# A change to a kernel

A Trainium2 kernel in Tile for eight cores. Each change is traced through the code before it is run; then its result is given, and at the end why.

## The inputs

From the reference program:

~~~python
kernel_name = 'mk_prb_d1_jaxref_r2_24aaca'
_drawn_inputs = setup_float32
def setup_float32(seed: int=0):
    np.random.seed(seed)
    _w = jnp.asarray
    def _L0_attn_setup():
        import jax, jax.numpy as jnp
        import numpy as np
        EMB = 512
        HEADS = 16
        HEAD_DIM = EMB // HEADS
        key = jax.random.key(0)
        ks = jax.random.split(key, 5)
        B, N = (2, 1024)
        x = jax.random.normal(ks[0], (B, N, EMB), dtype=jnp.float32)
        lim_qkv = 1.0 / np.sqrt(EMB)
        qkv_w = jax.random.uniform(ks[1], (3 * EMB, EMB), minval=-lim_qkv, maxval=lim_qkv, dtype=jnp.float32)
        qkv_b = jax.random.uniform(ks[2], (3 * EMB,), minval=-lim_qkv, maxval=lim_qkv, dtype=jnp.float32)
        proj_w = jax.random.uniform(ks[3], (EMB, EMB), minval=-lim_qkv, maxval=lim_qkv, dtype=jnp.float32)
        proj_b = jax.random.uniform(ks[4], (EMB,), minval=-lim_qkv, maxval=lim_qkv, dtype=jnp.float32)
        return {'x': x, 'qkv_w': qkv_w, 'qkv_b': qkv_b, 'proj_w': proj_w, 'proj_b': proj_b}
    _L0_attn_in = _L0_attn_setup()
    def _L0_ffn_setup():
        import jax, jax.numpy as jnp
        import numpy as np
        TOP_K = 2
        key = jax.random.key(0)
        ks = jax.random.split(key, 6)
        B, S, D, E = (8, 2048, 512, 8)
        s = 1.0 / np.sqrt(D)
        return {'x': jax.random.normal(ks[0], (B, S, D), dtype=jnp.float32), 'Wr': jax.random.normal(ks[1], (D, E), dtype=jnp.float32) * s, 'br': jnp.zeros((E,), dtype=jnp.float32), 'W1': jax.random.normal(ks[2], (E, D, D), dtype=jnp.float32) * s, 'b1': jnp.zeros((E, D), dtype=jnp.float32), 'W2': jax.random.normal(ks[3], (E, D, D), dtype=jnp.float32) * s, 'b2': jnp.zeros((E, D), dtype=jnp.float32)}
    _L0_ffn_in = _L0_ffn_setup()
    _d = {'L0_attn_x': _L0_attn_in['x'], 'L0_attn_qkv_w': _L0_attn_in['qkv_w'], 'L0_attn_qkv_b': _L0_attn_in['qkv_b'], 'L0_attn_proj_w': _L0_attn_in['proj_w'], 'L0_attn_proj_b': _L0_attn_in['proj_b'], 'L0_ffn_Wr': _L0_ffn_in['Wr'], 'L0_ffn_br': _L0_ffn_in['br'], 'L0_ffn_W1': _L0_ffn_in['W1'], 'L0_ffn_b1': _L0_ffn_in['b1'], 'L0_ffn_W2': _L0_ffn_in['W2'], 'L0_ffn_b2': _L0_ffn_in['b2']}
    _x0 = _d['L0_attn_x']
    _d['L0_attn_x'] = jax.random.normal(jax.random.fold_in(jax.random.key(0), 1), (4, 2048, 512), dtype=_x0.dtype)
    del _x0
    return _d
def setup_float32(seed=0):
    import zlib
    import numpy as np
    out = dict(_drawn_inputs(seed))
    spreads = {'L0_ffn_br': (0.0, 0.1), 'L0_ffn_b1': (0.0, 0.1), 'L0_ffn_b2': (0.0, 0.1)}
    factors = {'L0_attn_qkv_w': 3.531, 'L0_attn_qkv_b': 4.175, 'L0_attn_proj_b': 3.037}
    for name, (base, spread) in spreads.items():
        noise = np.random.default_rng([zlib.crc32(name.encode()), seed]).standard_normal(out[name].shape)
        drawn = base * np.exp(spread * noise) if base else spread * noise
        out[name] = jnp.asarray(drawn.astype(out[name].dtype))
    for name, factor in factors.items():
        out[name] = (out[name] * factor).astype(out[name].dtype)
    return out
def setup_inputs():
    return {k: jnp.asarray(v).astype(jnp.bfloat16) for k, v in setup_float32(0).items()}
~~~

## The kernel

This version passes the check below.

~~~python
import concourse.bass as bass
import concourse.tile as tile
from contextlib import ExitStack
from concourse import masks, mybir
F32 = mybir.dt.float32
BF16 = mybir.dt.bfloat16
I32 = mybir.dt.int32
U32 = mybir.dt.uint32
AF = mybir.ActivationFunctionType
ALU = mybir.AluOpType
AX = mybir.AxisListType
ACT = mybir.EngineType.Activation
PE = mybir.EngineType.PE
DVE = mybir.EngineType.DVE
SP = mybir.EngineType.SP
PSUM = bass.MemoryType.PSUM
D = 512
OWN = 1024
QC = 256
EPS = 1e-5
SCALE = 32 ** -0.5
GAMMA = 70.0
REC_MAX = 1e30
def input_shard_spec():
    return {"L0_attn_x": (("core_a", "core_b"), None, None)}
def kernel(tc: tile.TileContext, ins: dict, outs: list) -> None:
    nc = tc.nc
    ins = {k: v[tuple(slice(None) for _ in v.shape)] for k, v in ins.items()}
    x = ins["L0_attn_x"]
    qkv_w, qkv_b = ins["L0_attn_qkv_w"], ins["L0_attn_qkv_b"]
    proj_w, proj_b = ins["L0_attn_proj_w"], ins["L0_attn_proj_b"]
    Wr, br = ins["L0_ffn_Wr"], ins["L0_ffn_br"]
    W1, b1 = ins["L0_ffn_W1"], ins["L0_ffn_b1"]
    W2, b2 = ins["L0_ffn_W2"], ins["L0_ffn_b2"]
    out = outs[0][:, :, :].flatten_outer_dims()
    pid = nc.sync.partition_id()
    half = pid % 2
    base_own = nc.sync.snap(half * OWN)
    first = nc.s_assert_within(nc.sync.snap(6 - (pid - half)), 0, 6)
    partner = nc.s_assert_within(nc.sync.snap(pid + 1 - half * 2), 0, 7)
    with ExitStack() as st:
        st.enter_context(tc.manual_schedule(engines={PE, ACT, DVE, SP}))
        const = st.enter_context(tc.tile_pool(name="const", bufs=1))
        work = st.enter_context(tc.tile_pool(name="work", bufs=2))
        shp = st.enter_context(tc.tile_pool(name="shp", bufs=1))
        qp = st.enter_context(tc.tile_pool(name="qp", bufs=6))
        xt = [const.tile([128, 2, D], BF16, name=f"x{i}") for i in range(4)]
        def load_x(eng, i):
            src = x[0, bass.ds(base_own + i * 256, 256), :]
            eng.dma_start(out=xt[i][:], in_=src.rearrange("(t p) d -> p t d", p=128))
        qw_v = qkv_w.rearrange("(b p) d -> p b d", p=128)
        wraw = shp.tile([128, 12, D], BF16, name="wraw", offset=0)
        praw = shp.tile([128, 4, D], BF16, name="praw", offset=12 * 1024)
        nc.scalar.dma_start(out=wraw[:, 4, :], in_=qw_v[:, 4, :])
        for i in range(4):
            load_x(nc.sync, i)
        epst = const.tile([128, 1], F32, name="epst")
        nc.gpsimd.memset(epst[:], EPS)
        warm = const.tile([128, 1], F32, name="warm")
        nc.scalar.activation(warm[:], epst[:], AF.Sqrt)
        ident = const.tile([128, 128], BF16, name="ident")
        masks.make_identity(nc, ident[:])
        qb = const.tile([128, 12], BF16, name="qb")
        nc.scalar.dma_start(out=qb[:], in_=qkv_b.rearrange("(b p) -> p b", p=128))
        nc.scalar.dma_start(out=wraw[:, 0, :], in_=qw_v[:, 0, :])
        for b in (8, 9):
            nc.scalar.dma_start(out=wraw[:, b, :], in_=qw_v[:, b, :])
        x0r = const.tile([1, D], BF16, name="x0r")
        nc.sync.dma_start(out=x0r[:], in_=x[0, 0:1, :])
        x0c = const.tile([128, 4], BF16, name="x0c")
        nc.sync.dma_start(out=x0c[:], in_=x[0, 0, :].rearrange("(k p) -> p k", p=128))
        wr = const.tile([128, 4, 8], BF16, name="wr")
        nc.sync.dma_start(out=wr[:], in_=Wr.rearrange("(k p) e -> p k e", p=128))
        brr = const.tile([1, 8], BF16, name="brr")
        nc.sync.dma_start(out=brr[:], in_=br.unsqueeze(0))
        for g in range(1, 4):
            for part in range(3):
                if part < 2 or g > 1:
                    nc.sync.dma_start(out=wraw[:, part * 4 + g, :], in_=qw_v[:, part * 4 + g, :])
        nc.sync.dma_start(out=praw[:], in_=proj_w.rearrange("(b p) d -> p b d", p=128))
        onesb = const.tile([128, 128], BF16, name="onesb")
        nc.gpsimd.memset(onesb[:], 1.0)
        halves = const.tile([128, 32], BF16, name="halves")
        nc.gpsimd.memset(halves[:], 0.5)
        selr = const.tile([128, 128], BF16, name="selr")
        nc.gpsimd.memset(selr[:], 0.0)
        blk = const.tile([128, 128], BF16, name="blk")
        nc.gpsimd.memset(blk[:], 0.0)
        for j in range(4):
            nc.gpsimd.memset(selr[32 * j:32 * j + 1, :], 1.0)
            nc.gpsimd.memset(blk[32 * j:32 * j + 32, 32 * j:32 * j + 32], 1.0)
        sel3 = const.tile([4, 128], BF16, name="sel3")
        nc.gpsimd.memset(sel3[:], 1.0)
        nc.gpsimd.memset(sel3[0:2, :], 2.0)
        qbf = const.tile([128, 8], F32, name="qbf")
        steps = const.tile([128, 16], F32, name="steps")
        nc.gpsimd.memset(steps[:], 0.0)
        nc.gpsimd.memset(steps[:, 6:8], 1.0)
        pair = const.tile([128, 8], F32, name="pair")
        nc.sync.dma_start(out=pair[:], in_=steps[:, bass.ds(first, 8)])
        xnT = [const.tile([128, 4, 256], BF16, name=f"xnT{i}") for i in range(4)]
        xn, mvs, sds = {}, {}, {}
        st6s, rss, nms = {}, {}, {}
        def ln_stats(i):
            st6 = st6s[i] = lnp.tile([128, 2, 6], F32, name="st6")
            mvs[i] = lnp.tile([128, 2, 2], F32, name="mv")
            sds[i] = lnp.tile([128, 2], F32, name="sd")
        def ln_bn(i, t):
            nc.vector.bn_stats(st6s[i][:, t, :], xt[i][:, t, :])
        def ln_aggr(i):
            for t in range(2):
                nc.vector.bn_aggr(mvs[i][:, t, :], st6s[i][:, t, :])
        def ln_sqrt(i):
            nc.scalar.activation(sds[i][:], mvs[i][:, :, 1], AF.Sqrt, bias=epst[:])
        def ln_rs(i):
            rss[i] = lnp.tile([128, 2], F32, name="rs")
            nms[i] = lnp.tile([128, 2], F32, name="nm")
            nc.vector.reciprocal(rss[i][:], sds[i][:])
        def ln_apply(i):
            rs, nm = rss[i], nms[i]
            nc.vector.scalar_tensor_tensor(nm[:], mvs[i][:, :, 0], -1.0, rs[:], op0=ALU.mult, op1=ALU.mult)
            xn[i] = lnp.tile([128, 2, D], BF16, name="xn")
            nc.gpsimd.tensor_scalar(xn[i][:, 0, :], xt[i][:, 0, :], rs[:, 0:1], nm[:, 0:1], op0=ALU.mult, op1=ALU.add)
            nc.vector.tensor_scalar(xn[i][:, 1, :], xt[i][:, 1, :], rs[:, 1:2], nm[:, 1:2], op0=ALU.mult, op1=ALU.add)
        def transpose_pair(ps, i):
            for t in (1, 0):
                for k in range(4):
                    nc.tensor.transpose(ps[:, k, t * 128:t * 128 + 128], xn[i][:, t, k * 128:k * 128 + 128], ident[:])
            yield
            if i == 3:
                nc.scalar.copy(xnT[i][:, 0:2], ps[:, 0:2])
                nc.vector.tensor_copy(xnT[i][:, 2:4], ps[:, 2:4])
            else:
                nc.scalar.copy(xnT[i][:], ps)
        wT = const.tile([128, 12, 4, 128], BF16, name="wT")
        pT = const.tile([128, 4, D], BF16, name="pT")
        def w_transpose(ps, blks, cp):
            ps = ps.rearrange("p (j k c) -> p j k c", j=2, k=4)
            for j, b in enumerate(blks):
                for k in range(4):
                    nc.tensor.transpose(ps[:, j, k, :], wraw[:, b, k * 128:k * 128 + 128], ident[:])
            yield
            for j, b in enumerate(blks):
                cp(wT[:, b], ps[:, j])
        def p_transpose(ps, k0):
            ps = ps.rearrange("p (k c) -> p k c", k=2)
            for k in range(2):
                for b in range(4):
                    nc.tensor.transpose(ps[:, k, b * 128:b * 128 + 128], praw[:, b, (k0 + k) * 128:(k0 + k) * 128 + 128], ident[:])
            yield
            nc.vector.tensor_copy(pT[:, k0:k0 + 2, :], ps)
        QT, CR, sqq = {}, {}, {}
        KW = 1026
        KT = [const.tile([128, 2, KW], BF16, name=f"KT{g}") for g in range(4)]
        V = [const.tile([128, 2, 4, 2, 256], BF16, name=f"V{g}") for g in range(2)]
        kmx = [const.tile([128, 8], F32, name=f"kmx{g}") for g in range(4)]
        k2 = [const.tile([128, 1], F32, name=f"k2_{g}") for g in range(4)]
        sqk = {}
        def q_proj(ps, c, g):
            for k in range(4):
                nc.tensor.matmul(ps, wT[:, g, k, :], xnT[c][:, k, :], start=k == 0, stop=k == 3)
            yield
            QT[c, g] = qp.tile([128, QC], BF16, name="QT")
            nc.vector.tensor_scalar(QT[c, g][:], ps, qbf[:, g:g + 1], None, op0=ALU.add)
            sqq[c, g] = work.tile([128, QC], BF16, name="sqq", bufs=3)
            nc.vector.tensor_tensor(sqq[c, g][:], QT[c, g][:], QT[c, g][:], op=ALU.mult)
        def q_shift(ps, c, g):
            nc.tensor.matmul(ps, blk[:], sqq[c, g][:], start=True, stop=True)
            yield
            b = work.tile([128, QC], F32, name="qn")
            nc.vector.tensor_scalar(b[:], ps, k2[g][:], None, op0=ALU.mult)
            nc.vector.tensor_scalar(b[:].bitcast(I32), b[:].bitcast(I32), 1, None, op0=ALU.logical_shift_right)
            nc.vector.tensor_scalar(b[:].bitcast(I32), b[:].bitcast(I32), float(0x1FC00100), None, op0=ALU.add)
            CR[c, g] = qp.tile([128, QC], BF16, name="CR")
            nc.vector.tensor_scalar(CR[c, g][:], b[:], -1.01 / SCALE, GAMMA / SCALE, op0=ALU.mult, op1=ALU.add)
        def k_proj(ps, g, i, on_act=False):
            for k in range(4):
                nc.tensor.matmul(ps, wT[:, 4 + g, k, :], xnT[i][:, k, :], start=k == 0, stop=k == 3)
            yield
            dst = KT[g][:, i // 4, (i % 4) * 256:(i % 4) * 256 + 256]
            if on_act:
                nc.scalar.activation(dst, ps, AF.Identity, bias=qbf[:, 4 + g:5 + g])
            else:
                nc.vector.tensor_scalar(dst, ps, qbf[:, 4 + g:5 + g], None, op0=ALU.add)
            if not on_act:
                k_sq(g, i, nc.vector)
        def k_sq(g, i, eng):
            dst = KT[g][:, i // 4, (i % 4) * 256:(i % 4) * 256 + 256]
            sqk[g, i] = work.tile([128, 256], BF16, name="sqk", bufs=4)
            eng.tensor_tensor(sqk[g, i][:], dst, dst, op=ALU.mult)
        def k_norm(ps, g, i):
            nc.tensor.matmul(ps, blk[:], sqk[g, i][:], start=True, stop=True)
            yield
            nc.vector.tensor_reduce(kmx[g][:, i:i + 1], ps, op=ALU.max, axis=AX.X)
            if i == 3:
                nc.vector.tensor_reduce(kf(g, 0), kmx[g][:, 0:4], op=ALU.max, axis=AX.X)
        def kf(g, h):
            return KT[g][:, h, 1024:1026].bitcast(F32)
        rounds = []
        other = lambda buf: buf[:, bass.ds(partner, 1), :].rearrange("p o f -> p (o f)")
        def gather(src, name, n):
            rounds.append(name)
            buf = shp.tile([128, 8, n], BF16, name=name, offset=(16 + 17 * (len(rounds) % 2)) * 1024)
            with tc.collective(replica_groups=[list(range(8))], shared_outs=[buf[:]], sems=1) as cc:
                (recv,) = cc.sems
                inc = cc.remote_dma_broadcast_einops(buf[:], src, remote_sem=recv, repeat="R p f -> S p R f")
                cc.wait_inc(recv, inc, acquire=[buf[:]])
            return buf
        def k_share(g):
            nc.sync.dma_start(out=KT[g][:, 1, :], in_=other(gather(KT[g][:, 0, :], f"kb{g}", KW)))
        def v_share(r, gp=1):
            f = lambda h: V[gp][:, h, 2 * r:2 * r + 2].rearrange("p a b c -> p (a b c)")
            nc.sync.dma_start(out=f(1), in_=other(gather(f(0), f"vb{gp}{r}", 1024)))
        def k_max0():
            buf = const.tile([128, 8, 2], BF16, name="km0")
            with tc.collective(replica_groups=[list(range(8))], shared_outs=[buf[:]], sems=1) as cc:
                (recv,) = cc.sems
                inc = cc.remote_dma_broadcast_einops(buf[:], KT[0][:, 0, 1024:1026], remote_sem=recv, repeat="R p f -> S p R f")
                cc.wait_inc(recv, inc, acquire=[buf[:]])
            km = work.tile([128, 8], F32, name="km")
            nc.vector.scalar_tensor_tensor(km[:], buf[:].bitcast(F32).rearrange("p r o -> p (r o)"), SCALE * SCALE, pair[:],
                                           op0=ALU.mult, op1=ALU.mult)
            nc.vector.tensor_reduce(k2[0][:], km[:], op=ALU.max, axis=AX.X)
        def k_max(g):
            nc.vector.tensor_tensor(k2[g][:], kf(g, 0), kf(g, 1), op=ALU.max)
            nc.vector.tensor_scalar(k2[g][:], k2[g][:], SCALE * SCALE, None, op0=ALU.mult)
        def v_proj(ps, gp, i, on_act=False):
            ps = ps.rearrange("p (t c) -> p t c", t=2)
            w = wT[:, 8 + 2 * gp:10 + 2 * gp].rearrange("p g k c -> p k g c")
            for t in range(2):
                for k in range(4):
                    nc.tensor.matmul(ps[:, t, :].rearrange("p (g c) -> p g c", g=2), xnT[i][:, k, t * 128:t * 128 + 128], w[:, k],
                                     start=k == 0, stop=k == 3)
            yield
            (nc.scalar.copy if on_act else nc.vector.tensor_copy)(V[gp][:, i // 4, i % 4], ps)
        def v_bias(ps):
            for k in range(4):
                nc.tensor.matmul(ps[0:1, :], qb[:, 8 + k:9 + k], pT[:, k, :], start=k == 0, stop=k == 3)
            yield
            nc.vector.tensor_copy(bvr[:], ps[0:1, :])
            nc.sync.dma_start(out=brow[1:2, :], in_=bvr[:])
        def routing(ps):
            st6 = const.tile([1, 6], F32, name="r_st")
            mv = const.tile([1, 2], F32, name="r_mv")
            rs = const.tile([1, 1], F32, name="r_rs")
            nc.vector.bn_stats(st6[:], x0r[:])
            nc.vector.bn_aggr(mv[:], st6[:])
            nc.scalar.activation(rs[:], mv[:, 1:2], AF.Sqrt, bias=epst[0:1, :])
            nc.vector.reciprocal(rs[:], rs[:])
            for k in range(4):
                nc.tensor.matmul(ps[0:1, 0:8], x0c[:, k:k + 1], wr[:, k, :], start=k == 0, stop=k == 3)
            for k in range(4):
                nc.tensor.matmul(ps[0:1, 8:16], onesb[:, 0:1], wr[:, k, :], start=k == 0, stop=k == 3)
            yield
            d = const.tile([1, 16], F32, name="r_d")
            nc.vector.tensor_copy(d[:], ps[0:1, 0:16])
            t1 = const.tile([1, 8], F32, name="r_t1")
            nc.vector.tensor_scalar(t1[:], d[:, 8:16], mv[:, 0:1], None, op0=ALU.mult)
            nc.vector.tensor_tensor(t1[:], d[:, 0:8], t1[:], op=ALU.subtract)
            nc.vector.tensor_scalar(t1[:], t1[:], rs[:], None, op0=ALU.mult)
            sc = const.tile([1, 8], F32, name="r_sc")
            nc.vector.tensor_tensor(sc[:], t1[:], brr[:], op=ALU.add)
            mx = const.tile([1, 8], F32, name="r_mx")
            ix = const.tile([1, 8], U32, name="r_ix")
            nc.vector.max(mx[:], sc[:])
            nc.vector.max_index(ix[:], mx[:], sc[:])
            load_experts(ix)
        w1t = [const.tile([128, 4, D], BF16, name=f"w1_{e}") for e in range(2)]
        w2t = [const.tile([128, 4, D], BF16, name=f"w2_{e}") for e in range(2)]
        b1t = [const.tile([128, 4], BF16, name=f"b1_{e}") for e in range(2)]
        b1f = [const.tile([128, 4], F32, name=f"b1f_{e}") for e in range(2)]
        brow = const.tile([4, D], BF16, name="brow")
        bvr = const.tile([1, D], BF16, name="bvr")
        def load_experts(ix):
            nc.sync.dma_start(out=brow[0:1, :], in_=proj_b.unsqueeze(0))
            rr = [nc.sync.value_load(ix[0:1, e:e + 1], min_val=0, max_val=7) for e in range(2)]
            for e in range(2):
                nc.sync.dma_start(out=w1t[e][:], in_=W1[bass.ds(rr[e], 1), :, :].rearrange("o (k p) f -> p (o k) f", p=128))
                nc.sync.dma_start(out=b1t[e][:], in_=b1[bass.ds(rr[e], 1), :].rearrange("o (k p) -> p (o k)", p=128))
            for e in range(2):
                nc.sync.dma_start(out=w2t[e][:], in_=W2[bass.ds(rr[e], 1), :, :].rearrange("o (k p) f -> p (o k) f", p=128))
                nc.sync.dma_start(out=brow[2 + e:3 + e, :], in_=b2[bass.ds(rr[e], 1), :])
        HT = [const.tile([128, 2, 2, 4, 128], BF16, name=f"HT{c}") for c in range(4)]
        def ffn1(ps, e, h2, c):
            ps = ps.rearrange("p (h t q) -> p h t q", h=2, t=2)
            if h2 == 0 and c == 0:
                nc.vector.tensor_copy(b1f[e][:], b1t[e][:])
            for h in range(2):
                hb = 2 * h2 + h
                for k in range(4):
                    nc.tensor.matmul(ps[:, h].rearrange("p t q -> p (t q)"), w1t[e][:, k, hb * 128:hb * 128 + 128], xnT[c][:, k, :],
                                     start=k == 0, stop=k == 3)
            yield
            nc.vector.tensor_tensor(HT[c][:, :, e, 2 * h2:2 * h2 + 2, :].rearrange("p t h q -> p h t q"), ps,
                                    b1f[e][:, 2 * h2:2 * h2 + 2].unsqueeze(2).unsqueeze(3).broadcast_to([128, 2, 2, 128]), op=ALU.add)
        def gelu(c):
            sl = HT[c][:].rearrange("p a b c d -> p (a b c d)")
            nc.scalar.activation(sl, sl, AF.Gelu)
        def res(c, t):
            return HT[c][:, t].rearrange("p a b c -> p (a b c)").bitcast(F32)
        def ffn2(ps, c, t, part):
            if part == 0:
                nc.tensor.matmul(ps, sel3[:], brow[:], start=True, stop=False)
            for k in range(4):
                nc.tensor.matmul(ps, HT[c][:, t, part, k, :], w2t[part][:, k, :], start=False, stop=part == 1 and k == 3)
            yield
            if part == 1:
                nc.vector.scalar_tensor_tensor(res(c, t), ps, 0.5, xt[c][:, t, :], op0=ALU.mult, op1=ALU.add)
        OT = [const.tile([128, 4, QC], BF16, name=f"OT{c}") for c in range(4)]
        T2 = const.tile([128, QC], F32, name="T2")
        nc.gpsimd.memset(T2[:], 0.0)
        fl = const.tile([128, 2], F32, name="fl")
        Pt, PA, S = {}, {}, {}
        def qk(n, c, g, i):
            S[n] = [psS.tile([128, 2, 512], F32, name="S") for _ in range(2)]
            for j in range(4):
                sl = slice(32 * j, 32 * j + 32)
                nc.tensor.matmul(S[n][j // 2][:, j % 2, :].rearrange("p (b q) -> p b q", b=2), selr[sl, :],
                                 CR[c, g][sl, :].unsqueeze(1).broadcast_to([32, 2, QC]),
                                 start=True, stop=False, skip_group_check=True)
            for kb in range(2):
                for j in range(4):
                    sl = slice(32 * j, 32 * j + 32)
                    o = (i % 4) * 256 + kb * 128
                    nc.tensor.matmul(S[n][j // 2][:, j % 2, kb * 256:kb * 256 + 256], KT[g][sl, i // 4, o:o + 128],
                                     QT[c, g][sl, :], start=False, stop=True, skip_group_check=True)
        def expo(n):
            Pt[n] = pp.tile([128, 4, 2, QC], BF16, name="P")
            for h in range(2):
                nc.scalar.activation(Pt[n][:, 2 * h:2 * h + 2].rearrange("p j b q -> p j (b q)"), S[n][h][:], AF.Exp, scale=SCALE)
        def padd(n):
            PA[n] = pap.tile([128, 4, QC], BF16, name="PA")
            nc.vector.tensor_tensor(PA[n][:], Pt[n][:, :, 0, :], Pt[n][:, :, 1, :], op=ALU.add)
        def av(n, g, i, acc):
            for kb in range(2):
                for j in range(4):
                    nc.tensor.matmul(acc[32 * j:32 * j + 32, 0:256], V[g // 2][:, i // 4, i % 4, kb, (g % 2) * 128 + 32 * j:(g % 2) * 128 + 32 * j + 32],
                                     Pt[n][:, j, kb, :], start=i == 0 and kb == 0, stop=i == 7 and kb == 1, skip_group_check=True)
        def sums(n, i, acc):
            for j in range(4):
                nc.tensor.matmul(acc[32 * j:32 * j + 32, 256:512], halves[:], PA[n][:, j, :],
                                 start=False, stop=i == 7, skip_group_check=True)
        def attn_end(c, g, acc, last=False, check=True):
            asb = work.tile([128, 2, QC], F32, name="asb")
            rec = work.tile([128, QC], F32, name="rec")
            nc.vector.tensor_scalar(asb[:, 1, :], acc[:, 256:512], 1e-36, None, op0=ALU.max)
            nc.vector.tensor_copy(asb[:, 0, :], acc[:, 0:256])
            for h in range(2):
                sl = slice(h * 128, h * 128 + 128)
                nc.vector.reciprocal(rec[:, sl], asb[:, 1, sl])
                (nc.vector if last else nc.gpsimd).tensor_tensor(OT[c][:, g, sl], asb[:, 0, sl], rec[:, sl], op=ALU.mult)
            if last:
                nc.vector.tensor_reduce(fl[:, 1:2], rec[:], op=ALU.max, axis=AX.X)
            elif check:
                nc.gpsimd.tensor_tensor(T2[:], T2[:], rec[:], op=ALU.add)
        mine = {}
        def proj(ps, c, t):
            if t == 0:
                mine[c] = work.tile([128, 2 * D + 2], BF16, name="mine")
            for k in range(4):
                nc.tensor.matmul(ps, OT[c][:, k, t * 128:t * 128 + 128], pT[:, k, :], start=k == 0, stop=k == 3)
            yield
            nc.vector.scalar_tensor_tensor(mine[c][:, t * D:t * D + D], ps, 0.5, res(c, t), op0=ALU.mult, op1=ALU.add)
        def emit_out(c, flags=False):
            n = 2 * D + (2 if flags else 0)
            ev = shp.tile([128, 8, n], BF16, name=f"ev{c}", offset=(c % 2) * 16 * 1024)
            with tc.collective(replica_groups=[list(range(8))], shared_outs=[ev[:]], sems=1) as cc:
                (recv,) = cc.sems
                inc = cc.remote_dma_broadcast_einops(ev[:], mine[c][:, 0:n], remote_sem=recv, repeat="R p f -> S p R f")
                cc.wait_inc(recv, inc, acquire=[ev[:]])
            for r in range(8):
                dst = out[r * OWN + c * 256:r * OWN + c * 256 + 256, :].rearrange("(t p) d -> p t d", p=128)
                nc.sync.dma_start(out=dst, in_=ev[:, r, 0:2 * D].rearrange("p (t d) -> p t d", t=2))
            return ev
        with tc.tile_pool(name="ps0", bufs=1, space=PSUM) as ps0, tc.tile_pool(name="lnp", bufs=2) as lnp:
            def run(*gens):
                for gen in gens:
                    next(gen)
                for gen in gens:
                    next(gen, None)
            def tl(name, shape=(128, 256), dt=F32, bufs=1):
                return ps0.tile(list(shape), dt, name=name, bufs=bufs)[:]
            run(w_transpose(tl("w", [128, 1024], BF16), [4], nc.scalar.copy))
            w_ps = lambda: tl("w", [128, 1024], BF16)
            for i in range(8):
                if 1 <= i < 5:
                    ln_rs(i - 1)
                if i < 4:
                    ln_stats(i)
                    ln_bn(i, 0)
                if 1 <= i < 5:
                    ln_apply(i - 1)
                if i < 4:
                    ln_bn(i, 1)
                    ln_aggr(i)
                if i == 1:
                    nc.vector.tensor_copy(qbf[:], qb[:, 0:8])
                    run(w_transpose(w_ps(), [0, 8], nc.scalar.copy))
                if 1 <= i < 5:
                    run(transpose_pair(tl("x", [128, 4, 256], BF16, 2), i - 1))
                if 2 <= i < 6:
                    run(k_proj(tl("K", bufs=2), 0, i - 2, on_act=True))
                if i < 4:
                    ln_sqrt(i)
                if 3 <= i < 7:
                    k_sq(0, i - 3, nc.gpsimd if i < 5 else nc.vector)
                if i == 2:
                    run(q_proj(tl("N", bufs=1), 0, 0))
                if i == 3:
                    run(w_transpose(w_ps(), [9], nc.scalar.copy))
                if i == 4:
                    rt = routing(w_ps().bitcast(F32))
                    next(rt)
                if 4 <= i:
                    run(k_norm(tl("N", bufs=1), 0, i - 4))
                if i == 6:
                    nc.scalar.activation(warm[:], epst[:], AF.Exp)
            k_max0()
            k_share(0)
            for i in range(4):
                run(v_proj(tl("V", [128, 512], bufs=2), 0, i, on_act=True))
                if i % 2:
                    v_share(i // 2, 0)
            run(q_shift(tl("N", bufs=1), 0, 0))
            next(rt, None)
        pp = st.enter_context(tc.tile_pool(name="pp", bufs=4, reuse_waits="tile"))
        pap = st.enter_context(tc.tile_pool(name="pap", bufs=4, reuse_waits="tile"))
        psS = st.enter_context(tc.tile_pool(name="psS", bufs=3, space=PSUM, reuse_waits="tile"))
        psB = st.enter_context(tc.tile_pool(name="psB", bufs=1, space=PSUM, reuse_waits="tile"))
        bank = [psB.tile([128, 512], F32, name=f"bk{i}") for i in range(2)]
        work_q = []
        def add(due, cost, half, fn, *a):
            work_q.append((due, cost, half, fn, a))
        def h_w(bk, blks):
            return w_transpose(bk.bitcast(BF16), blks, nc.vector.tensor_copy)
        def h_p(bk, k0):
            return p_transpose(bk.bitcast(BF16), k0)
        f1 = [(e, h2, c) for e in range(2) for h2 in range(2) for c in range(4)]
        def add_q(c, g):
            add(g * 4 + c - 0.6, 530, True, q_proj, c, g)
            add(g * 4 + c - 0.4, 130, True, q_shift, c, g)
        for g in range(3):
            add_q(1, g)
            ks = 4 * g + (2 if g == 0 else 1.5)
            add(ks, 530, False, h_w, (4 + g + 1, g + 1))
            fill = [(1050, False, ffn1) + t for t in f1[:(5, 6, 5)[g]]]
            f1 = f1[(5, 6, 5)[g]:]
            if g == 1:
                fill += [(530, False, h_p, 0), (530, False, h_p, 2), (1050, False, v_bias)]
            if g == 0:
                fill[0:0] = [(260, False, h_w, (10, 11))] + [(1050, False, v_proj, 1, i) for i in range(4)]
            if g == 2:
                pass
            for i in range(4):
                add(ks, 530, True, k_proj, g + 1, i)
            add_q(2, g)
            for i in range(4):
                add(ks, 130, True, k_norm, g + 1, i)
            add(ks, 0, None, k_share, g + 1)
            add_q(3, g)
            for j, w in enumerate(fill):
                add(4 * g + 4 if g < 2 else 10, *w)
                if g == 0 and j in (2, 4):
                    add(4 * g + 4, 0, None, v_share, j // 2 - 1)
            add(4 * g + 3.4, 0, None, k_max, g + 1)
            add_q(0, g + 1)
        for c in range(1, 4):
            add_q(c, 3)
        N = 128
        order = [(c, g, i) for g in range(4) for c in range(4) for i in range(8)]
        acc_of = lambda n: bank[(n // 8) % 2]
        qk(0, *order[0])
        credit, CT = 0, 1500
        work_q.sort(key=lambda w: w[0])
        issued, pend = {}, []
        def ready(n, w, force):
            due, cost, half, fn, a = w
            if pend:
                return fn is ffn2 and a == pend[0]
            if fn is ffn2:
                return a[2] == 0 and (force or n % 8 != 1)
            if fn is k_norm:
                return (k_proj, a) in issued and (force or issued[k_proj, a] < n)
            if fn is q_shift:
                return (q_proj, a) in issued and (a[1] == 0 or (k_max, (a[1],)) in issued) and (force or issued[q_proj, a] < n)
            if fn is q_proj:
                return sum(f is q_proj and (q_shift, b) not in issued for f, b in issued) < 2
            if fn is k_share:
                return all((k_norm, (a[0], i)) in issued for i in range(4))
            if fn is v_share:
                return all((v_proj, (1, 2 * a[0] + i)) in issued for i in range(2))
            if fn is emit_out:
                return all((proj, (a[0], t)) in issued for t in range(2))
            if fn is k_max:
                return (k_share, a) in issued and (force or issued[k_share, a] < n - 9)
            return True
        def run_items(n, force=False, small=False):
            bk = bank[(n // 8 + (n % 8 > 1)) % 2]
            gens, h, total, now = [], 0, 0, []
            while h < 2:
                w = next((w for w in work_q if ready(n, w, force) and not (small and w[1] > 200)), None)
                if w is None:
                    break
                due, cost, half, fn, a = w
                if h and (half is not True or total + cost > 1100):
                    break
                work_q.remove(w)
                if half is None:
                    fn(*a)
                    issued[fn, a] = n
                    continue
                if fn is ffn2:
                    pend[:] = [(a[0], a[1], 1)] if a[2] == 0 else []
                gen = fn(bk[:, h * 256:h * 256 + 256] if half else bk[:], *a)
                next(gen)
                gens.append(gen)
                now.append((fn, a))
                total += cost
                h += 1 if half else 2
            for gen in gens:
                next(gen, None)
            for f in now:
                issued[f] = n
            return total
        for n in range(N + 4):
            u, i = n // 8, n % 8
            if n == 80:
                for c in range(4):
                    gelu(c)
                for c in range(4):
                    for t in range(2):
                        for part in range(2):
                            add(12 + c, 1050 + 260 * (part == 0), False, ffn2, c, t, part)
                work_q.sort(key=lambda w: w[0])
            if n < N:
                expo(n)
            if 1 <= n <= N:
                padd(n - 1)
            if n % 2 == 0 and n >= 2:
                for m in (n - 2, n - 1):
                    if m < N:
                        av(m, order[m][1], order[m][2], acc_of(m))
                for m in (n - 3, n - 2):
                    if 0 <= m < N:
                        sums(m, order[m][2], acc_of(m))
                        if order[m][2] == 7:
                            c, g, _ = order[m]
                            if m == N - 1:
                                nc.vector.tensor_reduce(fl[:, 0:1], T2[:], op=ALU.max, axis=AX.X)
                            attn_end(c, g, acc_of(m), last=m == N - 1)
                            if g == 3 and c < 3:
                                work_q[0:0] = [(0, 1050, False, proj, (c, 0)), (0, 1050, False, proj, (c, 1)), (0, 0, None, emit_out, (c,))]
            if n < N:
                left, pace = 0, 0
                for w in work_q:
                    left += w[1]
                    if w[0] > u:
                        pace = max(pace, left / max(1, (w[0] - u) * 8 - i))
                credit = min(credit + pace, 3500)
                if n == 80:
                    for _ in range(6):
                        credit -= run_items(n)
                elif work_q and i != 2:
                    if i % 2:
                        credit -= run_items(n)
                    else:
                        credit -= run_items(n, small=credit < CT)
                if i == 7:
                    while work_q and work_q[0][0] <= u + 1:
                        print("forced", u, work_q[0][3].__name__)
                        credit -= run_items(n, True)
            if n + 1 < N:
                qk(n + 1, *order[n + 1])
        while work_q:
            run_items(N - 1, True)
        for t in range(2):
            for _ in proj(bank[t][:], 3, t):
                pass
        nc.vector.tensor_tensor(mine[3][:, 2 * D:2 * D + 2].bitcast(F32), fl[:, 0:1], fl[:, 1:2], op=ALU.max)
        ev = emit_out(3, flags=True)
        fm = const.tile([128, 1], F32, name="fm")
        nc.vector.tensor_reduce(fm[:], ev[:, :, 2 * D:2 * D + 2].bitcast(F32).rearrange("p r o -> p (r o)"), op=ALU.max, axis=AX.X)
        fb = const.tile([128, 1], BF16, name="fb")
        nc.vector.tensor_scalar(fb[:], fm[:], REC_MAX, None, op0=ALU.is_gt)
        fc = const.tile([1, 1], I32, name="fc")
        nc.tensor.matmul(bank[0][0:1, 0:1], fb[:], onesb[:, 0:1], start=True, stop=True)
        nc.vector.tensor_scalar(fc[:], bank[0][0:1, 0:1], 1.0, None, op0=ALU.min)
        unsafe = nc.values_load(fc[0:1, 0:1], min_val=0, max_val=1)
        with tc.If(unsafe > 0):
            for c in range(4):
                for g in range(4):
                    for _ in q_proj(bank[0][:, 0:256], c, g):
                        pass
                    mq = work.tile([128, 2, 4, 2], F32, name="mq")
                    for t in range(2):
                        for j in range(4):
                            sl = slice(32 * j, 32 * j + 32)
                            for h in range(2):
                                sp = psS.tile([128, 2, 512], F32, name="S")
                                for a in range(2):
                                    nc.tensor.matmul(sp[:, a, :], QT[c, g][sl, t * 128:t * 128 + 128],
                                                     KT[g][sl, h, a * 512:a * 512 + 512], start=True, stop=True)
                                nc.vector.tensor_reduce(mq[:, t, j, h:h + 1], sp[:].rearrange("p a n -> p (a n)"), op=ALU.max, axis=AX.X)
                    ct = work.tile([128, 2, 4, 32], BF16, name="ct")
                    nc.vector.memset(ct[:], 0.0)
                    nc.vector.tensor_tensor(mq[:, :, :, 0], mq[:, :, :, 0], mq[:, :, :, 1], op=ALU.max)
                    nc.vector.tensor_scalar(ct[:, :, :, 0], mq[:, :, :, 0], -1.0, None, op0=ALU.mult)
                    CR[c, g] = qp.tile([128, QC], BF16, name="CR")
                    tp = bank[1][:].bitcast(BF16)
                    for t in range(2):
                        nc.tensor.transpose(tp[:, t * 128:t * 128 + 128], ct[:, t].rearrange("p h z -> p (h z)"), ident[:])
                    nc.vector.tensor_copy(CR[c, g][:], tp[:, 0:256])
                    for i in range(8):
                        n = N + (c * 4 + g) * 8 + i
                        qk(n, c, g, i)
                        expo(n)
                        padd(n)
                        av(n, g, i, bank[0])
                        sums(n, i, bank[0])
                    attn_end(c, g, bank[0], check=False)
                for t in range(2):
                    for _ in proj(bank[t][:], c, t):
                        pass
                emit_out(c)
~~~

## The check

Each version is built for the chip and then run in the instruction-level simulator with its race detector on. The run must end, and the outputs must be finite and agree with the reference within bounds. A version can fail by a data race, a semaphore race, a deadlock, NaN or inf, wrong values, a read of memory that it has not written, or a refusal by the build. The simulator fills memory that was never written with NaN and refuses most reads of bytes that still belong to an earlier tile. Tile gives a tile its slot at its first write; tiles of one tag take their slots in the order in which the code first writes them, while other ready work may be reordered; a deadlock over slots is found when the kernel is built.

## Change 1, to the kernel above

~~~diff
--- before.py
+++ after.py
@@ -251,9 +251,9 @@
                 nc.tensor.matmul(ps[0:1, 0:8], x0c[:, k:k + 1], wr[:, k, :], start=k == 0, stop=k == 3)
             for k in range(4):
                 nc.tensor.matmul(ps[0:1, 8:16], onesb[:, 0:1], wr[:, k, :], start=k == 0, stop=k == 3)
-            yield
             d = const.tile([1, 16], F32, name="r_d")
             nc.vector.tensor_copy(d[:], ps[0:1, 0:16])
+            yield
             t1 = const.tile([1, 8], F32, name="r_t1")
             nc.vector.tensor_scalar(t1[:], d[:, 8:16], mv[:, 0:1], None, op0=ALU.mult)
             nc.vector.tensor_tensor(t1[:], d[:, 0:8], t1[:], op=ALU.subtract)
@@ -382,7 +382,9 @@
                 return ps0.tile(list(shape), dt, name=name, bufs=bufs)[:]
             run(w_transpose(tl("w", [128, 1024], BF16), [4], nc.scalar.copy))
             w_ps = lambda: tl("w", [128, 1024], BF16)
-            for i in range(8):
+            def v_own(i):
+                run(v_proj(tl("V", [128, 512]), 0, i, on_act=True))
+            for i in range(7):
                 if 1 <= i < 5:
                     ln_rs(i - 1)
                 if i < 4:
@@ -393,6 +395,7 @@
                 if i < 4:
                     ln_bn(i, 1)
                     ln_aggr(i)
+                    ln_sqrt(i)
                 if i == 1:
                     nc.vector.tensor_copy(qbf[:], qb[:, 0:8])
                     run(w_transpose(w_ps(), [0, 8], nc.scalar.copy))
@@ -400,28 +403,29 @@
                     run(transpose_pair(tl("x", [128, 4, 256], BF16, 2), i - 1))
                 if 2 <= i < 6:
                     run(k_proj(tl("K", bufs=2), 0, i - 2, on_act=True))
-                if i < 4:
-                    ln_sqrt(i)
-                if 3 <= i < 7:
-                    k_sq(0, i - 3, nc.gpsimd if i < 5 else nc.vector)
+                    k_sq(0, i - 2, nc.gpsimd if i < 5 else nc.vector)
                 if i == 2:
-                    run(q_proj(tl("N", bufs=1), 0, 0))
+                    run(q_proj(tl("N", bufs=2), 0, 0))
+                    rt = routing(w_ps().bitcast(F32))
+                    next(rt)
                 if i == 3:
                     run(w_transpose(w_ps(), [9], nc.scalar.copy))
+                    v_own(0)
+                if 3 <= i:
+                    run(k_norm(tl("N", bufs=2), 0, i - 3))
                 if i == 4:
-                    rt = routing(w_ps().bitcast(F32))
-                    next(rt)
-                if 4 <= i:
-                    run(k_norm(tl("N", bufs=1), 0, i - 4))
-                if i == 6:
+                    v_own(1)
+                if i == 5:
                     nc.scalar.activation(warm[:], epst[:], AF.Exp)
+            qs = q_shift(tl("N", bufs=2), 0, 0)
+            next(qs)
             k_max0()
+            v_own(2)
             k_share(0)
-            for i in range(4):
-                run(v_proj(tl("V", [128, 512], bufs=2), 0, i, on_act=True))
-                if i % 2:
-                    v_share(i // 2, 0)
-            run(q_shift(tl("N", bufs=1), 0, 0))
+            v_share(0, 0)
+            next(qs, None)
+            v_own(3)
+            v_share(1, 0)
             next(rt, None)
         pp = st.enter_context(tc.tile_pool(name="pp", bufs=4, reuse_waits="tile"))
         pap = st.enter_context(tc.tile_pool(name="pap", bufs=4, reuse_waits="tile"))
~~~

### Trace

1. Hunks in order.
 - `routing`: `yield` moves below `nc.vector.tensor_copy(d[:], ps[0:1, 0:16])`. It touches PSUM tag "w" and const tile `r_d`.
 - New helper `v_own(i)`: `v_proj` of head groups 0 and 1 into tag "V", now with the default `bufs=1`. The loop shrinks from `range(8)` to `range(7)`.
 - `ln_sqrt(i)` moves up, directly behind `ln_aggr(i)`.
 - `k_sq(0, i - 2, ...)` now follows `k_proj(0, i - 2)` in the same trip. GpSimd takes blocks 0 to 2 and VectorE takes block 3.
 - `q_proj` uses "N" with `bufs=2`. `routing` starts at i=2 on tag "w".
 - At i=3, `[9]` is transposed and then `v_own(0)` runs. `k_norm(i - 3)` runs for i from 3. `v_own(1)` is at i=4. The Exp warm-up is at i=5.
 - Tail: `q_shift` starts before `k_max0`, then `v_own(2)`, `k_share(0)`, `v_share(0, 0)`, the rest of `q_shift`, `v_own(3)`, `v_share(1, 0)`, and the rest of `routing`.

2. Do the PSUM banks of `ps0` fit? "w" [128,1024] BF16 is 2 KiB, one bank. "x" [128,4,256] BF16 is 2 KiB, times 2. "K" pads to a bank, times 2. "V" [128,512] F32 is one bank, times 1. "N" pads to a bank, times 2. The sum is 1+2+2+1+2 = 8 banks, and the Trainium skill's PSUM page gives 8 per partition. The old sum was 1+2+2+2+1 = 8. Every "N" call (`q_proj`, `k_norm`, `q_shift`) says `bufs=2`, and "V" has only one caller in this pool. It fits.

3. Tag "w", one slot. Writers in code order: block [4], [0, 8] at i=1, routing at i=2, [9] at i=3. Could the i=3 transposes wait for ever on routing's tile? The generator stays suspended until the end, so any read of `ps` after `yield` would hold the slot behind work that itself needs the slot. The only read of `ps` is `nc.vector.tensor_copy(d[:], ps[0:1, 0:16])`, and it now stands before the `yield`. The remainder reads `d`, `mv`, `rs` and `brr`, all in `const`. The release of routing's tile therefore depends on instructions issued at i=2. This hunk is what makes the early start possible.

4. Can that copy be reached on VectorE? Its inputs are eight one-row matmuls, which need `x0c`, `wr` and `onesb`. The two DMAs are issued from SP before the loop, and the memset of `onesb` also precedes it. In front of the copy on VectorE stand `bn_stats(x0r)`, `bn_aggr`, and a reciprocal that waits for ScalarE's Sqrt. That Sqrt comes after `ln_sqrt(2)`, the `xnT[1]` copy and `k_proj` block 0's activation. The last two need transposes and matmuls already earlier on PE, the transposes fed by `xn[1]` from VectorE/GpSimd in the same trip, ahead of routing. No edge points from them to routing, so there is no cycle.

5. The two routing groups share a bank: columns 0:8, then 8:16, each with its own `start`. The first closes with `stop` at k=3 before the second starts. Clearing written bits does not clear data, by the skill's PSUM page, and no matmul accumulates into 0:8 afterwards. The copy reads 16 written columns of partition 0. Closed.

6. Does moving `ln_sqrt` create a read before a write or a slot cycle?
 - Trip 0: stats, bn, aggr, and Sqrt writes `sds[0]`.
 - Trip 1: `ln_rs(0)` reads `sds[0]`, then `ln_stats(1)`, `ln_apply(0)`, aggr(1), Sqrt(1).
 - Trip 3: `ln_stats(3)` takes the slot of block 1, whose last `mv` read was in `ln_apply(1)` at trip 2. `xn[2]` takes `xn[0]`'s slot, whose transposes were on PE in trip 1.
 - Trip 4: `ln_rs(3)` and `ln_apply(3)`, with `i < 4` false.
 ScalarE meets Sqrt(i) before the `xnT[i-1]` copy. Sqrt(i) needs only VectorE's aggr(i), which waits for `rs(i-1)` and not for that copy. Closed.

7. The chain of K blocks.
 - i=2: `transpose_pair(1)`, `k_proj(0,0)` from `xnT[0]` (written at i=1), then GpSimd `k_sq(0,0)`.
 - i=3: `k_proj(0,1)`, `k_sq(0,1)`, `k_norm(0,0)`, reading `sqk[0,0]`.
 - i=5: `k_proj(0,3)`, VectorE `k_sq(0,3)`, `k_norm(0,2)`.
 - i=6: `k_norm(0,3)`, and `if i == 3:` in `k_norm` writes `kf(0, 0)`.
 Blocks 0 to 3 are all covered with seven trips. `sqk` has four buffers for four tiles. GpSimd's operands in `k_sq` are `KT[0]` and `sqk`, both in SBUF, so its lack of a PSUM port does not matter. Could GpSimd's square delay a later `xn` into a cycle? `k_sq(0,0)` waits for ScalarE in trip 2, which waits for nothing that GpSimd does later. No.

8. The six "N" tiles in order are `q_proj`, `k_norm` 0 to 3, `q_shift`. The first five are drained inside `run`. `q_shift` is sixth, takes the slot of `k_norm(0,2)`, and is held open across `k_max0` and `v_own(2)`. No seventh "N" tile follows, so holding it blocks nobody. Its matmul needs `blk` and `sqq[0,0]` (written at i=2). The drain reads `k2[0]`, which `k_max0` reduces into before `next(qs, None)`. Only that drain uses `k2`, so issuing the matmul early reads nothing unwritten.

9. V reads. `v_own(0)` at i=3 needs `wT` blocks 8 (i=1) and 9 (same trip, earlier) and `xnT[0]`. `v_own(1)` at i=4 needs `xnT[1]` (i=2). `v_own(2)` uses `xnT[2]` (i=3), and `v_own(3)` uses `xnT[3]` (i=4). The single "V" slot is emptied by each `scalar.copy` before the next `v_own` is written, and that copy waits only for its own matmuls.

10. The sends. `v_share(0, 0)` sends blocks 0 and 1, done by i=4. `v_share(1, 0)` sends 2 and 3, and `v_own(3)` stands just before it. `k_share(0)` sends `KT[0][:, 0, :]` with the two maximum columns, complete after i=6. The collective order is still km0, kb0, vb00, vb01 on every core. Offsets: kb0 33 KiB, vb00 16 KiB, vb01 33 KiB, as before. Does vb01 overwrite kb0 while it is being read? The SP copy out of kb0 is recorded before vb01 takes the bytes. The handshake lies inside `tc.collective`, whose body is not printed. Its order and reuse distance are unchanged, so the diff adds no new pairing there.

11. Leaving the pool: `next(qs, None)` is inside the `with`, so no `ps0` read remains for `psS`/`psB`. `next(rt, None)` touches only `const` and SP loads. Sqrt is last used by routing at i=2 and `ln_sqrt(3)` at i=3, so the Exp at i=5 only warms a table. The arithmetic is unchanged apart from the engine that squares block 2.

12. Weighing: no fault was found. The riskiest access is the i=3 transpose into the single "w" slot while `routing` is suspended; the moved `tensor_copy` of `ps[0:1, 0:16]` before `yield` closes it. Next is the `q_shift` bank held over `k_max0`, closed by its being the last "N" tile. The residual doubt is the unseen collective body. The forecast is a pass.

Verdict before the run: it passes the check (chance of passing: 90 in 100).

### Result

The version passed the check.

## Why change 1 passed

A near version deadlocked:

~~~text
concourse.bass_interp.DeadlockException: Deadlock detected!
Tile w_412 (needed by I-413, InstMatmult from kernel.py::141) is waiting for a slot of tag 'w' (without tag= or offset=, a tile's tag is its name) of pool 'ps0' (bufs=1); all of that tag's slots are held by w_363.
If the tiles on a line above must be live at the same time, raise bufs= for their tag or give some of them another tag.
Core 0, ins I-414, InstMatmult from kernel.py::141 deadlocked waiting for instruction I-413, InstMatmult from kernel.py::141 to start in instruction I-414
[cut]
~~~

From that version to this one:

~~~diff
--- before.py
+++ after.py
@@ -252,7 +252,7 @@
             for k in range(4):
                 nc.tensor.matmul(ps[0:1, 8:16], onesb[:, 0:1], wr[:, k, :], start=k == 0, stop=k == 3)
-            yield
             d = const.tile([1, 16], F32, name="r_d")
             nc.vector.tensor_copy(d[:], ps[0:1, 0:16])
+            yield
             t1 = const.tile([1, 8], F32, name="r_t1")
             nc.vector.tensor_scalar(t1[:], d[:, 8:16], mv[:, 0:1], None, op0=ALU.mult)
~~~

The tightest place is tag "w" of `ps0`, which has one slot. Change 1 starts `routing` at i=2 on `w_ps().bitcast(F32)`, suspends it, and at i=3 writes the next "w" tile through `run(w_transpose(w_ps(), [9], nc.scalar.copy))`. The rest of `routing` runs only at `next(rt, None)`, after the loop.

What keeps this sound is that `nc.vector.tensor_copy(d[:], ps[0:1, 0:16])`, the only read of routing's tile, now stands before `yield`. It is issued at i=2, so the slot can be released before the transposes of block 9. What follows the `yield` reads only tiles of `const` and inputs in DRAM.

The near version differs in the place of that `yield` alone. There the copy comes after the whole loop. Its message has w_412 waiting for tag 'w' with every slot held by w_363: line 141 is the transpose in `w_transpose`, and the only "w" tile it writes after routing's is block 9's, so that tile waits for routing's. The holder's last read then stands on VectorE behind the `k_norm` reductions, and their matmuls stand on PE behind the block 9 transposes that wait for the slot: a cycle. The rule, that a tile keeps its slot until its last access and that one tag's tiles take slots in code order, comes from the message and the stated check.

In the kernel before the change, routing was the last "w" tile, started at i=4 after block 9, so its late read blocked nobody.

On a chip. No chip run of this version is shown, and a pass in the simulator leaves that open.

The trace in hindsight. The forecast was right, and step 3 decided it: it named the suspended generator, the single "w" slot and the moved copy, which is exactly what the near version's deadlock confirms. Recounted: banks 1+2+2+1+2 = 8 of 8; six "N" tiles, with `q_shift` last; four `sqk` tiles in four buffers; seven trips cover `k_norm` blocks 0 to 3. The collective's handshake in step 10 rested on a body that is not printed; the pass settles that doubt for the simulator only.

To carry over. When a suspended generator is started earlier on a one-slot PSUM tag, check that every read of its tile is issued before the next tile of that tag is first written, not after the resume.
